# A change to a kernel

A Trainium2 kernel in raw Bass. Each change is traced through the code before it is run; then its result is given, and at the end why.

## The inputs

From the reference program:

~~~python
kernel_name = 'mk_seq_postln_d1_jaxref_r4_f3a9bd'
_drawn_inputs = setup_inputs
def setup_inputs(seed: int=0):
    np.random.seed(seed)
    _w = jnp.asarray
    def _L0_attn_setup():
        import jax, jax.numpy as jnp
        import numpy as np
        B, L, D = (2, 512, 256)
        H = 16
        DH = D // H
        def rope_tables(seq_len, dim):
            inv_freq = 1.0 / 10000.0 ** (jnp.arange(0, dim, 2, dtype=jnp.float32) / dim)
            t = jnp.arange(seq_len, dtype=jnp.float32)
            freqs = jnp.outer(t, inv_freq)
            emb = jnp.concatenate([freqs, freqs], -1)
            return (jnp.cos(emb), jnp.sin(emb))
        def rotate_half(x):
            x1, x2 = (x[..., :x.shape[-1] // 2], x[..., x.shape[-1] // 2:])
            return jnp.concatenate([-x2, x1], axis=-1)
        key = jax.random.key(seed)
        k1, k2, k3 = jax.random.split(key, 3)
        x = jax.random.normal(k1, (B, L, D), dtype=jnp.float32)
        Wqkv = jax.random.normal(k2, (D, 3 * D), dtype=jnp.float32) / np.sqrt(D)
        Wo = jax.random.normal(k3, (D, D), dtype=jnp.float32) / np.sqrt(D)
        return {'x': x, 'Wqkv': Wqkv, 'Wo': Wo}
    _L0_attn_in = _L0_attn_setup()
    def _L0_ffn_setup():
        import jax, jax.numpy as jnp
        import numpy as np
        D, H, O, E, TOPK = (256, 1024, 256, 8, 2)
        B, S = (4, 256)
        key = jax.random.key(seed)
        ks = jax.random.split(key, 12)
        std = 0.02
        return {'hidden_states': jax.random.normal(ks[0], (B, S, D), dtype=jnp.float32), 'norm_weight': jnp.ones((D,), dtype=jnp.float32), 'router_w': jax.random.normal(ks[1], (E, D), dtype=jnp.float32) * std, 'sw1': jax.random.normal(ks[2], (D, H), dtype=jnp.float32) * (1.0 / np.sqrt(D)), 'sb1': jnp.zeros((H,), dtype=jnp.float32), 'sw2': jax.random.normal(ks[3], (H, O), dtype=jnp.float32) * (1.0 / np.sqrt(H)), 'sb2': jnp.zeros((O,), dtype=jnp.float32), 'ew1': jax.random.normal(ks[4], (E, D, H), dtype=jnp.float32) * (1.0 / np.sqrt(D)), 'eb1': jnp.zeros((E, H), dtype=jnp.float32), 'ew2': jax.random.normal(ks[5], (E, H, O), dtype=jnp.float32) * (1.0 / np.sqrt(H)), 'eb2': jnp.zeros((E, O), dtype=jnp.float32)}
    _L0_ffn_in = _L0_ffn_setup()
    _d = {'L0_attn_x': _L0_attn_in['x'], 'L0_attn_Wqkv': _L0_attn_in['Wqkv'], 'L0_attn_Wo': _L0_attn_in['Wo'], 'L0_ffn_norm_weight': _L0_ffn_in['norm_weight'], 'L0_ffn_router_w': _L0_ffn_in['router_w'], 'L0_ffn_sw1': _L0_ffn_in['sw1'], 'L0_ffn_sb1': _L0_ffn_in['sb1'], 'L0_ffn_sw2': _L0_ffn_in['sw2'], 'L0_ffn_sb2': _L0_ffn_in['sb2'], 'L0_ffn_ew1': _L0_ffn_in['ew1'], 'L0_ffn_eb1': _L0_ffn_in['eb1'], 'L0_ffn_ew2': _L0_ffn_in['ew2'], 'L0_ffn_eb2': _L0_ffn_in['eb2']}
    _x0 = _d['L0_attn_x']
    _d['L0_attn_x'] = jax.random.normal(jax.random.fold_in(jax.random.key(seed), 1), (8, 512, 256), dtype=_x0.dtype)
    del _x0
    return _d
def setup_inputs(seed=0):
    import zlib
    import numpy as np
    out = dict(_drawn_inputs(seed))
    spreads = {'L0_ffn_norm_weight': (1.0, 0.2),
     'L0_ffn_sb1': (0.0, 0.1),
     'L0_ffn_sb2': (0.0, 0.1),
     'L0_ffn_eb1': (0.0, 0.1),
     'L0_ffn_eb2': (0.0, 0.1)}
    factors = {}
    for name, (base, spread) in spreads.items():
        noise = np.random.default_rng([zlib.crc32(name.encode()), seed]).standard_normal(out[name].shape)
        drawn = base * np.exp(spread * noise) if base else spread * noise
        out[name] = jnp.asarray(drawn.astype(out[name].dtype))
    for name, factor in factors.items():
        out[name] = (out[name] * factor).astype(out[name].dtype)
    return out
~~~

## The kernel

This version passes the check below. Parts that the changes do not touch are left out, as marked.

~~~python
from contextlib import ExitStack
import concourse.bass as bass
from concourse import mybir
import numpy as np
F32 = mybir.dt.float32
F32R = mybir.dt.float32r
BF16 = mybir.dt.bfloat16
U32 = mybir.dt.uint32
I32 = mybir.dt.int32
ALU = mybir.AluOpType
# ... lines 11 to 16 stand in the diff
    def sb(self, name, shape, dt):
        return self.ctx.enter_context(self.nc.sbuf_tensor(f"{self.tag}_{name}", shape, dt))
    def ps(self, name, shape, dt):
        return self.ctx.enter_context(self.nc.psum_tensor(f"{self.tag}_{name}", shape, dt))
    def sem(self, name):
        return self.ctx.enter_context(self.nc.semaphore(f"{self.tag}_{name}"))
def attention(nc, xT, Wqkv, rope_cos, rope_sin, attn_out, slots_x, norm):
    D, T = xT.shape
    DH, L = rope_cos.shape[2], P * rope_cos.shape[1]
    H = D // DH
    B = T // L
    NT = L // P
# ... lines 29 to 38 left out
    FIRST = 1
    PASSES = (NG - FIRST - 1) // BODY
    HEAD = FIRST
    QK_LEAD, V_LEAD = 6, 4
# ... lines 43 to 53 left out
    with ExitStack() as ctx:
# ... lines 55 to 92 left out
        s_xh, s_xl = a.sem("x_hi"), a.sem("x_lo")
# ... lines 94 to 125 left out
        def wait(eng, it, s, v, per_group):
            if it is None and v <= 0:
                return
            assert v > 0, (v, s)
            eng.wait_ge(s, at(it, v, per_group))
        def groups(eng, period, after_loop=None, passes=PASSES):
# ... lines 132 to 150 left out
        def _(sp):
# ... lines 152 to 159 left out
            slots = slots_x.rearrange("(p r) d -> p (r d)", p=P)
# ... lines 161 to 180 left out
            def period(p, it):
                if (p + QK_LEAD) % NT == 0 and valid((p + QK_LEAD) // NT + 2, B):
                    load_x((p + QK_LEAD) // NT + 2, it)
                if p >= NT and p % NT == 0:
                    store_out(p // NT - 1, it)
                if valid(p + 1, NG):
                    place_max(p + 1, it)
                if p == NG - NT + 1:
                    sp.wait_ge(s_zero, zeroed)
                    sp.wait_ge(s_const, 2)
                    for b in range(B - 1):
                        if b >= B - 3:
                            sp.wait_ge(s_ost[b % 2], 16 * (b // 2 + 1))
                        norm.load_attention(sp, attn_out, b)
# ... lines 195 to 199 left out
        def _(pool):
# ... lines 201 to 218 left out
            def period(p, it):
                tile = p + QK_LEAD
                if not valid(tile, NT * B):
                    return
                b, t = tile // NT, tile % NT
                st = terms(stack, b, t)
                wait(pool, it, s_qrd, tile + 1, 1)
                pool.tensor_tensor(rr[:, :], rc[:, :], rs[:, :], ALU.add).then_inc(s_rr, 1)
                wait(pool, it, s_p1, tile + 1, 1)
                pool.tensor_tensor(heads_of(r1), heads_of(rr), st[:, :, 0, :], ALU.subtract).then_inc(s_r1, 1)
                wait(pool, it, s_p2, tile + 1, 1)
                pool.tensor_tensor(st[:, 0:H, 5, :], heads_of(r1)[:, 0:H], st[:, 0:H, 4, :], ALU.subtract).then_inc(s_p3, 1)
                wait(pool, it, s_p3, tile + 1, 1)
                pool.tensor_tensor(st[:, H:, 2, :], heads_of(r1)[:, H:], st[:, H:, 4, :], ALU.subtract).then_inc(s_qsp, 1)
                if t == NT - 1 and valid(tile + 1, NT * B):
                    x_lo(b + 1, it)
            groups(pool, period)
        @block.tensor
        def _(pe):
# ... lines 238 to 266 left out
            QK, OUT, MAX, VALUE = range(4)
            def take_psX(p, use, it):
                if it is not None:
                    last = {QK: (s_vev, p + V_LEAD, 1), OUT: (s_qrd, p + QK_LEAD + 1, 1),
# ... lines 271 to 298 left out
            def project(tile, c, it, value):
# ... lines 300 to 305 left out
                rows = slice(t * P, (t + 1) * P)
# ... lines 307 to 311 left out
            def period(p, it):
# ... lines 313 to 334 left out
        def _(act):
# ... lines 336 to 373 left out
            def period(p, it):
                for u in range(U):
                    n = p * U + u
                    if u == SPLIT_X and (p + QK_LEAD + 1) % NT == 0 and valid(p + QK_LEAD + 1, NT * B):
                        x_hi((p + QK_LEAD + 1) // NT, it)
                    if valid(n, NG * U):
                        exps(n, it)
                    k = n + T_LEAD
                    if valid(k // 4, NG * G) and k % 4 == 2:
                        copy_head(k // 4, it)
                    if u == COPY_OUT and valid(p - 1, NG):
                        copy_out(p - 1, it)
                    if u == COPY_V and valid(p + V_LEAD, NT * B):
                        copy_v(p + V_LEAD, it)
                    if u == SPREAD and valid(p + QK_LEAD - 1, NT * B):
                        spread(p + QK_LEAD - 1, it)
            groups(act, period)
        @block.vector
        def _(dve):
            LINKS = 4
            done = [0]
            def link(ins):
                ins.then_inc(s_dve, 1)
                done[0] += 1
# ... lines 398 to 467 left out
            dve.tensor_tensor(xl[:, 0], xt[:, 0], xh[:, 0].bitcast(F32), ALU.subtract).then_inc(s_xl, 1)
            dve.wait_ge(s_init, 8)
            dve.wait_ge(s_tab, 32)
            def period(p, it):
# ... lines 472 to 487 left out
                        copy_max(p + 1, it)
# ... lines 489 to 495 stand in the diff
        self.acc = a.sb("acc", [P, T // P, D], F32)
        self.s_at = [a.sem(f"attention_loaded{b}") for b in range(T // L)]
        self.NT = L // P
    def load_attention(self, sp, attn, b):
        src = attn.rearrange("(b t p) d -> b p t d", t=self.NT, p=P)
        sp.dma_start(self.acc[:, b * self.NT:(b + 1) * self.NT, :], src[b]).then_inc(self.s_at[b], 16)
def norm_and_route(nc, x, attn, Wo, norm_w, router_wT, sw1, sb1c, sw2, sb2, rows, given, m):
    T, D = attn.shape
    DC, NT = D // P, given.NT
    E = router_wT.shape[1]
    NB = T // (NT * P)
    TILES = NB * NT
    SWP = DC * sw1.shape[1] // 512
    SPLIT_FROM = 6
    with ExitStack() as ctx:
# ... lines 511 to 515 left out
        nw = a.sb("nw", [P, D], F32)
# ... lines 517 to 521 left out
        sd = a.sb("sd", [P, 4, 4], F32)
# ... lines 523 to 536 left out
        s_y = a.sem("residual_added")
# ... lines 538 to 543 left out
        s_xw = a.sem("x1_weighted")
        s_row = a.sem("normed")
# ... lines 546 to 552 left out
        def _(sp):
# ... lines 554 to 559 left out
            for b in range(NB):
                if b >= 2:
                    sp.wait_ge(s_y, NT * (b - 1))
# ... lines 563 to 572 left out
        def _(pool):
# ... lines 574 to 579 left out
            )):
                step().then_inc(s_id, 1)
                pool.wait_ge(s_id, k + 1)
            pool.wait_ge(s_w, 32)
# ... lines 584 to 590 stand in the diff
                    pool.tensor_tensor(m.sw_lo[q // SWP][:, q % SWP, :], sw[q // SWP][:, q % SWP, :],
                                       m.sw_hi[q // SWP][:, q % SWP, :].bitcast(F32), ALU.subtract).then_inc(s_swl, 1)
            pool.wait_ge(s_xw, TILES)
# ... lines 594 to 643 left out
        def _(act):
            act.wait_ge(s_id, 4)
            for slot in range(SLOTS):
                turn, dev, rms, scale, norm, route = stages(slot, (0, 2, 3, 5, 6, 7))
# ... lines 648 to 657 left out
                if dev is not None:
                    i = dev
                    act.wait_ge(s_var, i + 1)
                    act.activation(sd[:, i % 4, 0:1], mv[:, i % 4, 1:2], ACT.Sqrt, bias=eps[:, 0:1]).then_inc(s_sd, 1)
                if rms is not None:
                    i = rms
                    act.wait_ge(s_ms, i + 1)
                    act.activation(sd[:, i % 4, 2:3], ms[:, i % 4, :], ACT.Sqrt, bias=eps[:, 1:2]).then_inc(s_rms, 1)
                if scale is not None:
# ... lines 667 to 673 stand in the diff
                    act.activation(m.rowsT[:, :, i * P:(i + 1) * P], psN[i % 2][:, 0:D].rearrange("p (c q) -> p c q", c=DC),
                                   ACT.Copy).then_inc(s_ncp, 1)
                if route is not None:
# ... lines 677 to 680 left out
        def _(dve):
            done = [0]
            def link(ins):
                ins.then_inc(s_dve, 1)
                done[0] += 1
                dve.wait_ge(s_dve, done[0])
            for slot in range(SLOTS):
                proj, dev, rms = stages(slot, (1, 3, 4))
                if dev is not None:
# ... lines 690 to 692 left out
                    dve.tensor_scalar(m.acc[:, i, :], y[:, i % 4, :], mv[:, i % 4, 0:1], sd[:, i % 4, 1:2],
                                      ALU.subtract, ALU.mult).then_inc(s_x1, 1)
                    dve.scalar_tensor_tensor(ms[:, i % 4, :], mv[:, i % 4, 1:2], sd[:, i % 4, 1:2], sd[:, i % 4, 1:2],
                                             ALU.mult, ALU.mult).then_inc(s_ms, 1)
# ... lines 697 to 710 left out
class Nth:
    def __init__(self, k, it=None, base=0):
        self.k, self.it, self.base = k, it, base
        self.parity = k % 2
        self.n = k if it is None else k + it * 2
    def is_number(self, n):
        return self.it is None and self.k == n
    def next(self):
        return Nth(self.k + 1, self.it)
    def before(self):
        return Nth(self.k - 1, self.it)
    def wait(self, eng, s, per, off):
        v = per * self.k + off
        if self.it is None:
            if v > 0:
                eng.wait_ge(s, v)
        else:
            assert v + 2 * per > 0
            eng.wait_ge(s, v + self.it * (2 * per))
class Shared:
    def __init__(self, a, m, first, buffers=1):
        self.m, self.first, self.buffers = m, first, buffers
        self.DC, self.D = m.rowsT.shape[1], m.acc.shape[2]
        self.HC = m.sb1.shape[1]
# ... lines 735 to 743 left out
        self.up_done = a.sem("up")
# ... lines 745 to 760 left out
    def up(self, pe, n, first=0, last=None):
# ... lines 762 to 783 left out
    def hidden_lo(self, eng, n, h):
        n.wait(eng, self.relu_done, self.HC, h + 1)
        hh, hl = self.hidden_of(n)
        eng.tensor_tensor(hl[:, h, :], self.h32[:, h % 4, :], hh[:, h, :].bitcast(F32),
                          ALU.subtract).then_inc(self.lo_ready, 1)
    def down(self, pe, n, part=0, parts=1):
# ... lines 790 to 794 left out
        for step in range(part * steps, (part + 1) * steps):
            r, h = divmod(step, self.HC)
            if r == 0:
                n.wait(pe, self.lo_ready, self.HC, h + 1)
            ps, rows = self.psD[n.parity][:, r, :], slice(r * P, (r + 1) * P)
# ... lines 800 to 804 left out
    def add(self, dve, n):
# ... lines 806 to 816 stand in the diff
    with ExitStack() as ctx:
        a = Steps(nc, ctx, "shr")
# ... lines 819 to 824 stand in the diff
        both = a.sb("both", [P, TILES, E], F32)
        top = a.sb("top", [P, 2, TILES], F32)
        kt = a.sb("kt", [P, TILES], F32)
# ... lines 828 to 836 left out
        past = a.sb("past", [P, NL, E], F32)
        tef = a.sb("tef", [P, NL], F32)
        shared = Shared(a, m, 0)
# ... lines 840 to 845 stand in the diff
        s_bias = a.sem("bias_added")
        s_slot = a.sem("slots")
        s_tile = a.sem("tile_experts")
        s_sc = [a.sem(f"rows_scattered{i}") for i in range(2)]
# ... lines 850 to 853 left out
        first = mk[:, E + MOST + NL:E + MOST + NL + TILES]
        assert marks.shape[1] == E + MOST + NL + TILES
        block = ctx.enter_context(nc.Block())
# ... lines 857 to 872 stand in the diff
            def do(n):
                shared.up(pe, n)
                if n.is_number(RANK_AFTER):
# ... lines 876 to 879 left out
                    pe.matmul(psC[:, 0:TILES * E], ones[:, :], flat, start=True, stop=True).then_inc(s_rank, 1)
# ... lines 881 to 893 left out
        def _(dve):
            done = [0]
            def link(ins):
                ins.then_inc(s_dve, 1)
                done[0] += 1
                dve.wait_ge(s_dve, done[0])
# ... lines 900 to 922 left out
            def place():
# ... lines 924 to 940 left out
                dve.tensor_copy(m.slot[:, :, :], spot[:, :, :]).then_inc(s_slot, 1)
# ... lines 942 to 946 left out
            def add_bias(n, j):
                n.wait(dve, shared.added, 1, -1 if j == 0 else 0)
                some = m.acc[:, bass.ds(n.n * 4 + (2 * j - 8), 2), :]
                dve.tensor_tensor(some, some, m.sb2[:, :].unsqueeze(1).to_broadcast([P, 2, m.sb2.shape[1]]), ALU.add).then_inc(s_bias, 1)
            def do(n):
                for h in range(shared.HC):
                    if h % 2 == 1:
                        shared.hidden_hi(dve, n, h, POOLED)
# ... lines 955 to 992 stand in the diff
        E, D, HID = ew1.shape
        self.last = E - 1
        self.w1 = [a.sb("w1_0", [P, D // P, HID], F32)]
        self.w2 = [a.sb("w2_0", [P, HID // P, D], F32)]
        self.b1 = a.sb("b1", [P, 2, HID // P], F32)
        self.b2 = a.sb("b2", [P, 2, D], F32)
        self.s_w1 = [a.sem(f"w1_loaded{i}") for i in range(2)]
        self.s_w2 = [a.sem(f"w2_loaded{i}") for i in range(2)]
        self.s_b1 = [a.sem(f"b1_loaded{i}") for i in range(2)]
        self.s_b2 = [a.sem(f"b2_loaded{i}") for i in range(2)]
        self.sources = ew1, eb1c, ew2, eb2
# ... lines 1004 to 1006 left out
    def load_w1(self, sp, k, e):
        src = self.sources[0]
        sp.dma_start(self.w1[k][:, :, :], src[bass.ds(e, 1)].rearrange("o (c p) h -> p (o c) h", p=P)).then_inc(self.s_w1[k], 16)
    def load_b1(self, sp, k, e):
        sp.dma_start(self.b1[:, k, :], self.sources[1][bass.ds(e, 1)].rearrange("o p h -> p (o h)")).then_inc(self.s_b1[k], 16)
    def load_w2(self, sp, k, e):
        src = self.sources[2]
        sp.dma_start(self.w2[k][:, :, :], src[bass.ds(e, 1)].rearrange("o (c p) d -> p (o c) d", p=P)).then_inc(self.s_w2[k], 16)
    def load_b2(self, sp, k, e):
        sp.dma_start(self.b2[:, k, :], self.sources[3][bass.ds(e, 1), :].to_broadcast([P, self.b2.shape[2]])).then_inc(self.s_b2[k], 16)
    def load_first(self, sp, m):
# ... lines 1018 to 1027 stand in the diff
    RT = LT // P
    WP = HC // 2
    assert NL % 2 == 1 and RT * D == 512 and DC * LT == 512
    with ExitStack() as ctx:
        a = Steps(nc, ctx, "exp")
        weights.add_second(a)
        ident = a.sb("ident", [P, P], F32)
        w1h = a.sb("w1h", [P, DC, HID], F32R)
# ... lines 1036 to 1042 stand in the diff
        hl = a.sb("hl", [P, HC, LT], F32R)
        ys = a.sb("ys", [P, 2, RT, D], F32)
        psT = a.ps("psT", [P, DC, LT], F32)
# ... lines 1046 to 1051 stand in the diff
        s_w1h, s_w1l = a.sem("w1_hi"), a.sem("w1_lo")
        s_w2h, s_w2l = a.sem("w2_hi"), a.sem("w2_lo")
        s_up = a.sem("up")
        s_rel = a.sem("relu")
        s_hh, s_hl = a.sem("hidden_hi"), a.sem("hidden_lo")
        s_dn = a.sem("down")
# ... lines 1058 to 1075 stand in the diff
                v = per_tile * self.n + off
                if self.it is None:
                    if v > 0:
# ... lines 1079 to 1085 stand in the diff
                    if v > 0:
# ... lines 1087 to 1110 stand in the diff
                        weights.load_w1(sp, t.k, expert_of(t))
                if late.exists() and not (late.it is None and late.n == 0):
                    e = expert_of(late)
                    late.wait(sp, s_rel, HC, -HC)
                    weights.load_b1(sp, late.k, e)
                    late.wait(sp, s_w2l, WP, -WP)
                    weights.load_w2(sp, late.k, e)
            for n in range(5):
                step(Tile(n))
# ... lines 1120 to 1138 stand in the diff
            pool.memset(ident[:, :], 0.0).then_inc(s_id, 1)
            pool.wait_ge(s_id, 1)
            pool.affine_select(out=ident[:, :], in_=ident[:, :], compare_op=ALU.not_equal, fill=1.0,
                               base=0, pattern=[[-1, P]], channel_multiplier=1).then_inc(s_id, 1)
            def w2_lo(t, q):
# ... lines 1144 to 1155 stand in the diff
            def turn(t):
                t.wait_pair(pe, s_x, 16, 1)
                t.wait(pe, s_xl, 1, 0)
# ... lines 1159 to 1161 left out
                ins.then_inc(s_tr, 1)
            def down(t, h):
                if h == 0:
                    t.wait(pe, s_y, 1, -1)
# ... lines 1166 to 1168 left out
                for r in range(RT):
                    ps, rows = psD[t.k][:, r, :], slice(r * P, (r + 1) * P)
# ... lines 1171 to 1175 left out
            def up(t, h):
# ... lines 1177 to 1188 left out
            def period(t):
                nxt, ahead = t.plus(1), t.plus(2)
                for h in range(HC):
                    if t.exists():
                        down(t, h)
                    if nxt.exists():
                        up(nxt, h)
                    if h == 1 and ahead.exists():
                        turn(ahead)
# ... lines 1198 to 1200 left out
        def _(act):
# ... lines 1202 to 1215 left out
            def relu(t, q):
                if q == 0:
                    t.wait_pair(act, s_b1, 16, 1)
                t.wait(act, s_up, HC, 2 * q + 2)
# ... lines 1220 to 1222 left out
            def period(t):
                up, ahead = t.plus(1), t.plus(2)
                for q in range(WP):
                    if up.exists():
                        relu(up, q)
                    if q == 1 and ahead.exists():
                        rows_hi(ahead)
                    if ahead.exists():
                        w1_hi(ahead, q)
                    if up.exists():
                        w2_hi(up, q)
# ... lines 1234 to 1236 left out
            periods(act, period)
        @block.vector
# ... lines 1239 to 1244 stand in the diff
                dve.tensor_tensor(w1_piece(w1l, q), w1_piece(w1[t.k], q), w1_piece(w1h, q).bitcast(F32),
                                  ALU.subtract).then_inc(s_w1l, 1)
            def hidden_hi(t, q):
                t.wait(dve, s_rel, HC, 2 * q + 2)
                dve.tensor_copy(hh[:, 2 * q:2 * q + 2, :], psU[q][:, :, :]).then_inc(s_hh, 1)
            def hidden_lo(t, q):
                t.wait(dve, s_hh, WP, q + 1)
                dve.tensor_tensor(hl[:, 2 * q:2 * q + 2, :], psU[q][:, :, :], hh[:, 2 * q:2 * q + 2, :].bitcast(F32),
# ... lines 1253 to 1259 stand in the diff
            def period(t):
                was, up, ahead = t.plus(-1), t.plus(1), t.plus(2)
                for q in range(WP):
                    if up.exists():
                        hidden_hi(up, q)
                    if q == 0 and was.exists():
                        output(was)
                    if q >= 1 and ahead.exists():
                        w1_lo(ahead, q - 1)
                    if up.exists():
                        hidden_lo(up, q)
                    if q == 1 and ahead.exists():
# ... lines 1272 to 1290 stand in the diff
        mv = a.sb("mv", [P, R, 2], F32)
# ... lines 1292 to 1299 stand in the diff
        s_o = a.sem("normed")
        s_y = a.sem("summed")
# ... lines 1302 to 1317 stand in the diff
            def link(ins):
                ins.then_inc(s_dve, 1)
                done[0] += 1
                dve.wait_ge(s_dve, done[0])
            dve.memset(eps[:, :], 1e-5).then_inc(s_eps, 1)
            shared.rows_lo(dve, Nth(0))
# ... lines 1324 to 1336 stand in the diff
                if slot >= 2:
                    j = slot - 2
                    r = j % R
                    dve.wait_ge(s_sd, j + 1)
# ... lines 1341 to 1349 stand in the diff
                    shared.add(dve, Nth(n - 2))
# ... lines 1351 to 1359 left out
        def _(act):
            shared.rows_hi(act, Nth(0))
            act.wait_ge(s_eps, 1)
            for slot in range(TILES + 3):
# ... lines 1364 to 1369 left out
                if 1 <= slot <= TILES:
                    i = slot - 1
                    act.wait_ge(s_var, i + 1)
                    act.activation(sd[:, i % R, 0:1], mv[:, i % R, 1:2], ACT.Sqrt, bias=eps[:, 0:1]).then_inc(s_sd, 1)
                if slot >= 3:
# ... lines 1375 to 1377 left out
                    if j >= R:
                        act.wait_ge(s_st[r], 16 * (j // R))
# ... lines 1380 to 1386 stand in the diff
                sp.wait_ge(s_st[r], 16 * (TILES // R))
class Carried:
    def __init__(self, nc, ctx, acc, T, D, E, HID, list_tile):
# ... lines 1390 to 1394 left out
        self.acc = acc
# ... lines 1396 to 1412 left out
        self.gate = a.sb("gate", [P, 2, n], F32)
# ... lines 1414 to 1437 stand in the diff
    from concourse.bass_utils import run_bass_kernel_spmd
    x = np.asarray(L0_attn_x)
    B, L, D = x.shape
    T = B * L
    x2 = np.ascontiguousarray(x.reshape(T, D))
    E, _, HID = L0_ffn_ew1.shape
    DH, LT = 16, 256
# ... lines 1445 to 1450 left out
    tri = np.triu(np.ones((P, P), np.float32), 1)
    lists = (2 * T + E * (LT - 1)) // LT
    marks = np.concatenate([
# ... lines 1454 to 1459 stand in the diff
        "Wqkv": np.asarray(L0_attn_Wqkv),
        "rope_cos": by_tile(np.cos(angles)),
# ... lines 1462 to 1470 left out
        "eb1c": np.ascontiguousarray(np.asarray(L0_ffn_eb1).reshape(E, HID // P, P).transpose(0, 2, 1)),
        "ew2": np.asarray(L0_ffn_ew2),
# ... lines 1473 to 1478 stand in the diff
    out = nc.dram_tensor("out", (T, D), F32, kind="ExternalOutput").ap()
# ... lines 1480 to 1482 left out
~~~

## The check

Each version is built for the chip and then run in the instruction-level simulator with its race detector on. The run must end, and the outputs must be finite and agree with the reference within bounds. A version can fail by a data race, a semaphore race, a deadlock, NaN or inf, wrong values, a read of memory that it has not written, or a refusal by the build. The simulator fills memory that was never written with NaN and refuses most reads of bytes that still belong to an earlier tile.

## Change 1, to the kernel above

~~~diff
--- before.py
+++ after.py
@@ -11,6 +11,8 @@
 ACT = mybir.ActivationFunctionType
 AX_X = mybir.AxisListType.X
 P = 128
+HOME = 4
+SPARE = 4 * P
 class Steps:
     def __init__(self, nc, ctx, tag):
         self.nc, self.ctx, self.tag = nc, ctx, tag
@@ -489,7 +491,7 @@
             def after_loop():
                 done[0] += LINKS * BODY * (PASSES - 1)
             groups(dve, period, after_loop)
-EARLY_BLOCKS = 10
+EARLY_BLOCKS = 11
 class NormInputs:
     def __init__(self, nc, ctx, T, L, D):
         a = Steps(nc, ctx, "pre")
@@ -584,7 +586,7 @@
             pool.wait_ge(s_sw, 64)
             for i in range(TILES):
                 pool.wait_ge(s_x1, i + 1)
-                pool.tensor_tensor(rows[:, i, :], m.acc[:, i, :], nw[:, :], ALU.mult).then_inc(s_xw, 1)
+                pool.tensor_tensor(rows[:, i, 0:D], m.acc[:, i, :], nw[:, :], ALU.mult).then_inc(s_xw, 1)
                 if SPLIT_FROM - 5 <= i < SPLIT_FROM - 5 + 4 * SWP and (i - SPLIT_FROM + 5) % 2 == 0:
                     q = (i - SPLIT_FROM + 5) // 2
                     pool.wait_ge(s_swh, q + 1)
@@ -667,7 +669,7 @@
                     i = scale
                     act.wait_ge(s_irms, i + 1)
                     act.wait_ge(s_xw, i + 1)
-                    act.activation(rows[:, i, :], rows[:, i, :], ACT.Identity, scale=sd[:, i % 4, 3:4]).then_inc(s_row, 1)
+                    act.activation(rows[:, i, 0:D], rows[:, i, 0:D], ACT.Identity, scale=sd[:, i % 4, 3:4]).then_inc(s_row, 1)
                 if norm is not None:
                     i = norm
                     act.wait_ge(s_ntr, i + 1)
@@ -806,11 +808,13 @@
         n.wait(dve, self.down_done, 1, 1)
         acc = self.m.acc[:, bass.ds(n.n * 2 + self.first, 2), :]
         dve.tensor_tensor(acc, self.psD[n.parity][:, :, :], acc, ALU.add).then_inc(self.added, 1)
-def shared_and_dispatch(nc, tri, marks, slots_x, rows, weights, m):
+def shared_and_dispatch(nc, tri, marks, homes, slots_x, rows, weights, m):
     TILES, E = m.logits.shape[1], m.logits.shape[2]
     NB = m.early_blocks
     RANK_AFTER = 1
     POOLED = 2
+    LOOPED = (NB - 1) // 2 * 2
+    BIASED = TILES // 4
     LT = m.list_tile
     NL = m.tile_expert.shape[1]
     MOST = TILES * P // LT
@@ -819,6 +823,7 @@
         trs = a.sb("trs", [P, P], F32)
         ones = a.sb("ones", [P, P], F32)
         mk = a.sb("mk", [P, marks.shape[1]], F32)
+        home = a.sb("home", [P, 2, TILES], F32)
         prb = a.sb("prb", [P, TILES, E], F32)
         key = a.sb("key", [P, TILES, E], F32)
         oh = a.sb("oh", [P, 2, TILES, E], F32)
@@ -840,6 +845,8 @@
         psR = a.ps("psR", [P, 512], F32)
         psC = a.ps("psC", [P, 512], F32)
         s_k = a.sem("constants")
+        s_home = a.sem("homes_loaded")
+        s_put = a.sem("homes_put")
         s_sig = a.sem("probabilities")
         s_both = a.sem("experts_marked")
         s_rank = a.sem("ranks")
@@ -857,16 +864,17 @@
         @block.sync
         def _(sp):
             sp.dma_start(mk[:, :], marks).then_inc(s_k, 16)
+            sp.dma_start(home[:, :, :], homes[:, SPARE // P:].rearrange("p (k t) -> p k t", k=2)).then_inc(s_home, 16)
             sp.dma_start(trs[:, :], tri).then_inc(s_k, 16)
             sp.wait_ge(s_tile, 1)
             weights.load_first(sp, m)
         def run(eng, blocks):
             for n in range(POOLED):
                 blocks(Nth(n))
-            with eng.Fori(1, NB // 2 - 1) as it:
+            with eng.Fori(1, LOOPED // 2) as it:
                 for k in range(2):
                     blocks(Nth(k, it))
-            for n in range(NB - 2, NB):
+            for n in range(LOOPED, NB):
                 blocks(Nth(n))
         @block.tensor
         def _(pe):
@@ -955,38 +963,53 @@
                     shared.hidden_lo(dve, n, h)
                 if not n.is_number(NB - 1):
                     shared.rows_lo(dve, n.next())
-                add_bias(n, 0)
-                n.wait(dve, s_bias, 2, -3)
+                biased = n.it is not None or n.k < POOLED + BIASED
+                if biased:
+                    add_bias(n, 0)
+                    n.wait(dve, s_bias, 2, -3)
                 shared.add(dve, n.before())
-                add_bias(n, 1)
-            assert 2 * (NB - 2) == TILES // 2
+                if biased:
+                    add_bias(n, 1)
             shared.rows_lo(dve, Nth(0))
             choose()
             shared.rows_lo(dve, Nth(1))
             shared.rows_lo(dve, Nth(2))
             shared.add(dve, Nth(0))
             place()
-            with dve.Fori(1, NB // 2 - 1) as it:
+            with dve.Fori(1, LOOPED // 2) as it:
                 for k in range(2):
                     do(Nth(k, it))
-            for n in range(NB - 2, NB):
+            for n in range(LOOPED, NB):
                 do(Nth(n))
-            dve.wait_ge(s_bias, 2 * (NB - 2))
+            dve.wait_ge(s_bias, 2 * BIASED)
             shared.add(dve, Nth(NB - 1))
         @block.gpsimd
         def _(pool):
             for n in range(POOLED):
                 for h in range(shared.HC):
                     shared.hidden_lo(pool, Nth(n), h)
-            pool.wait_ge(s_slot, 1)
-            for i in range(TILES):
-                for k in range(2):
-                    if i >= 1:
-                        pool.wait_ge(s_sc[k], 16 * i)
+            D = m.acc.shape[2]
+            pool.memset(rows[:, :, D:], 0.0).then_inc(s_put, 1)
+            pool.wait_ge(s_home, 16)
+            pool.wait_ge(s_put, 1)
+            per_sem = TILES // 2 * 16
+            for k in range(2):
+                if k == 0:
+                    pool.tensor_copy(rows[:, :, D], home[:, k, :]).then_inc(s_put, 1)
+                    pool.wait_ge(s_slot, 1)
+                else:
+                    for j in range(2):
+                        pool.wait_ge(s_sc[j], per_sem)
+                    pool.tensor_copy(rows[:, :, D], home[:, k, :]).then_inc(s_put, 1)
+                pool.wait_ge(s_put, k + 2)
+                for i in range(TILES):
+                    landed = k * per_sem + 16 * (i // 2)
+                    if landed:
+                        pool.wait_ge(s_sc[i % 2], landed)
                     pool.indirect_dma_start(slots_x, bass.IndirectOffsetOnAxis(ap=m.slot[:, k, i:i + 1], axis=0),
-                                            rows[:, i, :], None).then_inc(s_sc[k], 16)
+                                            rows[:, i, :], None).then_inc(s_sc[i % 2], 16)
             for k in range(2):
-                pool.wait_ge(s_sc[k], 16 * TILES)
+                pool.wait_ge(s_sc[k], 2 * per_sem)
 class ExpertWeights:
     def __init__(self, nc, ctx, ew1, eb1c, ew2, eb2):
         a = Steps(nc, ctx, "ew")
@@ -1018,10 +1041,10 @@
         e = sp.value_load(m.tile_expert[0:1, 0:1], min_val=0, max_val=self.last)
         for load in (self.load_w1, self.load_b1, self.load_w2, self.load_b2):
             load(sp, 0, e)
-def experts(nc, slots_x, weights, slots_y, m):
+def experts(nc, slots_x, weights, homes, rows_y, m):
     w1, w2, b1, b2 = weights.w1, weights.w2, weights.b1, weights.b2
     s_w1, s_w2, s_b1, s_b2 = weights.s_w1, weights.s_w2, weights.s_b1, weights.s_b2
-    D, HID = slots_x.shape[1], w1[0].shape[2]
+    D, HID = rows_y.shape[1], w1[0].shape[2]
     DC, HC = D // P, HID // P
     LT = m.list_tile
     NL = m.tile_expert.shape[1]
@@ -1036,7 +1059,9 @@
         w1l = a.sb("w1l", [P, DC, HID], F32R)
         w2h = a.sb("w2h", [P, HC, D], F32R)
         w2l = a.sb("w2l", [P, HC, D], F32R)
-        xs = a.sb("xs", [P, 2, RT, D], F32)
+        xs = a.sb("xs", [P, 2, RT, slots_x.shape[1]], F32)
+        home = a.sb("home", [P, 4, RT], U32)
+        spare = a.sb("spare", [P, 2, RT], F32)
         xh = a.sb("xh", [P, 2, DC, LT], F32R)
         xl = a.sb("xl", [P, 2, DC, LT], F32R)
         hh = a.sb("hh", [P, HC, LT], F32R)
@@ -1046,6 +1071,7 @@
         psU = [a.ps(f"psU{i}", [P, 2, LT], F32) for i in range(WP)]
         psD = [a.ps(f"psD{i}", [P, RT, D], F32) for i in range(2)]
         s_id = a.sem("identity")
+        s_spare = a.sem("spare_loaded")
         s_x = [a.sem(f"rows_loaded{i}") for i in range(2)]
         s_tr = a.sem("rows_turned")
         s_xh, s_xl = a.sem("rows_hi"), a.sem("rows_lo")
@@ -1058,18 +1084,17 @@
         s_y = a.sem("outputs")
         s_st = [a.sem(f"stored{i}") for i in range(2)]
         x_tile = slots_x.rearrange("(n r p) d -> n p r d", r=RT, p=P)
-        y_tile = slots_y.rearrange("(n r p) d -> n p r d", r=RT, p=P)
         def w1_piece(t, q):
             return t[:, :, q * 2 * P:(q + 1) * 2 * P]
         def w2_piece(t, q):
             return t[:, 2 * q:2 * q + 2, :]
         class Tile:
-            def __init__(self, n, it=None):
-                self.n, self.it = n, it
+            def __init__(self, n, it=None, step=2):
+                self.n, self.it, self.step = n, it, step
                 self.k = n % 2
-                self.j = n if it is None else n + it * 2
+                self.j = n if it is None else n + it * step
             def plus(self, d):
-                return Tile(self.n + d, self.it)
+                return Tile(self.n + d, self.it, self.step)
             def exists(self):
                 return self.it is not None or 0 <= self.n < NL
             def wait(self, eng, s, per_tile, off):
@@ -1079,7 +1104,7 @@
                         eng.wait_ge(s, v)
                 else:
                     assert v > 0
-                    eng.wait_ge(s, v + self.it * (2 * per_tile))
+                    eng.wait_ge(s, v + self.it * (self.step * per_tile))
             def wait_pair(self, eng, s, per_use, uses):
                 v = per_use * (self.n // 2 + uses)
                 if self.it is None:
@@ -1087,24 +1112,20 @@
                         eng.wait_ge(s[self.k], v)
                 else:
                     assert v > 0
-                    eng.wait_ge(s[self.k], v + self.it * per_use)
+                    eng.wait_ge(s[self.k], v + self.it * (self.step // 2 * per_use))
         block = ctx.enter_context(nc.Block())
         @block.sync
         def _(sp):
-            def store(t):
-                sp.dma_start(y_tile[bass.ds(t.j, 1)].rearrange("o p r d -> p (o r) d"), ys[:, t.k]).then_inc(s_st[t.k], 16)
+            sp.dma_start(spare[:, :, :], homes[:, 0:2 * RT].rearrange("p (k r) -> p k r", k=2)).then_inc(s_spare, 16)
             def expert_of(t):
                 return sp.value_load(m.tile_expert[0:1, bass.ds(t.j, 1)], min_val=0, max_val=weights.last)
             def step(t):
-                late, out, was = t.plus(-1), t.plus(-3), t.plus(-5)
-                if was.exists():
-                    was.wait(sp, s_y, 1, 1)
-                    store(was)
+                late, out = t.plus(-1), t.plus(-3)
                 if out.exists() and not (out.it is None and out.n == 0):
                     out.wait(sp, s_y, 1, -1)
                     weights.load_b2(sp, out.k, expert_of(out))
                 if t.exists():
-                    t.wait(sp, s_tr, 1, -1)
+                    t.wait(sp, s_xl, 1, -1)
                     sp.dma_start(xs[:, t.k], x_tile[bass.ds(t.j, 1)].rearrange("o p r d -> p (o r) d")).then_inc(s_x[t.k], 16)
                     if not (t.it is None and t.n == 0):
                         t.wait(sp, s_w1l, WP, -WP)
@@ -1120,19 +1141,17 @@
             with sp.Fori(0, (NL - 5) // 2) as it:
                 for n in (5, 6):
                     step(Tile(n, it))
-            for n in range(NL, NL + 5):
+            for n in range(NL, NL + 3):
                 step(Tile(n))
-            for k in range(2):
-                sp.wait_ge(s_st[k], 16 * ((NL + 1 - k) // 2))
-        LOOP = (3, NL - 2)
-        assert (LOOP[1] - LOOP[0]) % 2 == 0
-        def periods(eng, period):
-            for n in range(-1, LOOP[0]):
+        FIRST, LAST = 3, NL - 2
+        def periods(eng, period, step=2):
+            passes = (LAST - FIRST) // step
+            for n in range(-1, FIRST):
                 period(Tile(n))
-            with eng.Fori(0, (LOOP[1] - LOOP[0]) // 2) as it:
-                for n in range(LOOP[0], LOOP[0] + 2):
-                    period(Tile(n, it))
-            for n in range(LOOP[1], NL):
+            with eng.Fori(0, passes) as it:
+                for n in range(FIRST, FIRST + step):
+                    period(Tile(n, it, step))
+            for n in range(FIRST + passes * step, NL):
                 period(Tile(n))
         @block.gpsimd
         def _(pool):
@@ -1144,12 +1163,25 @@
                 t.wait(pool, s_w2h, WP, q + 1)
                 pool.tensor_tensor(w2_piece(w2l, q), w2_piece(w2[t.k], q), w2_piece(w2h, q).bitcast(F32),
                                    ALU.subtract).then_inc(s_w2l, 1)
+            def scatter(t):
+                for r in range(RT):
+                    pool.indirect_dma_start(rows_y, bass.IndirectOffsetOnAxis(ap=home[:, t.n % 4, r:r + 1], axis=0),
+                                            ys[:, t.k, r, :], None).then_inc(s_st[t.k], 16)
             def period(t):
-                up = t.plus(1)
+                was, up = t.plus(-1), t.plus(1)
                 for q in range(WP):
+                    if q == 1 and was.exists():
+                        was.wait(pool, s_y, 1, 1)
                     if up.exists():
                         w2_lo(up, q)
-            periods(pool, period)
+                    if q == 1 and was.exists():
+                        scatter(was)
+            periods(pool, period, 4)
+            last = Tile(NL - 1)
+            last.wait(pool, s_y, 1, 1)
+            scatter(last)
+            for k in range(2):
+                pool.wait_ge(s_st[k], 16 * RT * ((NL + 1 - k) // 2))
         @block.tensor
         def _(pe):
             pe.wait_ge(s_id, 2)
@@ -1239,6 +1271,8 @@
         def _(dve):
             def rows_lo(t):
                 t.wait(dve, s_xh, 1, 1)
+                t.wait_pair(dve, s_st, 16 * RT, -1)
+                dve.tensor_tensor(home[:, t.n % 4, :], xs[:, t.k, :, D], spare[:, t.k, :], ALU.max)
                 dve.tensor_tensor(xl[:, t.k], psT[:, :, :], xh[:, t.k].bitcast(F32), ALU.subtract).then_inc(s_xl, 1)
             def w1_lo(t, q):
                 t.wait(dve, s_w1h, WP, q + 1)
@@ -1253,7 +1287,7 @@
                                   ALU.subtract).then_inc(s_hl, 1)
             def output(t):
                 t.wait_pair(dve, s_b2, 16, 1)
-                t.wait_pair(dve, s_st, 16, 0)
+                t.wait_pair(dve, s_st, 16 * RT, 0)
                 t.wait(dve, s_dn, 1, 1)
                 dve.tensor_tensor(ys[:, t.k], psD[t.k][:, :, :], b2[:, t.k, :].unsqueeze(1).to_broadcast([P, RT, D]),
                                   ALU.add).then_inc(s_y, 1)
@@ -1272,19 +1306,22 @@
                         rows_lo(ahead)
                 if ahead.exists():
                     w1_lo(ahead, WP - 1)
+            dve.wait_ge(s_spare, 16)
             rows_lo(Tile(0))
             for q in range(WP):
                 w1_lo(Tile(0), q)
-            periods(dve, period)
+            periods(dve, period, 4)
             output(Tile(NL - 1))
-def combine(nc, slots_y, out, m):
+def combine(nc, rows_y, out, m):
     T, D = out.shape
     TILES = T // P
-    R, RG = 8, 8
+    R, QT, RQ = 8, 4, 3
+    QUADS = TILES // QT
     NB = TILES // 2 - m.early_blocks
+    AHEAD = 2
     with ExitStack() as ctx:
         a = Steps(nc, ctx, "out")
-        g = a.sb("g", [P, RG, 2, D], F32)
+        g = a.sb("g", [P, RQ, 2, QT, D], F32)
         y = a.sb("y", [P, R, D], F32)
         o = a.sb("o", [P, R, D], F32)
         st = a.sb("st", [P, R, 6], F32)
@@ -1292,8 +1329,9 @@
         sd = a.sb("sd", [P, R, 3], F32)
         shared = Shared(a, m, 2 * m.early_blocks, buffers=2)
         eps = a.sb("eps", [P, 1], F32)
-        s_g = [a.sem(f"gathered{i}") for i in range(RG)]
+        s_g = [a.sem(f"outputs_loaded{i}") for i in range(RQ)]
         s_eps = a.sem("eps_set")
+        s_y1 = a.sem("second_added")
         s_var = a.sem("variance")
         s_sd = a.sem("deviation")
         s_nm = a.sem("mean_scaled")
@@ -1302,16 +1340,17 @@
         s_st = [a.sem(f"stored{i}") for i in range(R)]
         s_dve = a.sem("vector_chain")
         block = ctx.enter_context(nc.Block())
+        def wait_outputs(eng, i):
+            q = i // QT
+            if i % QT == 0:
+                eng.wait_ge(s_g[q % RQ], 32 * (q // RQ + 1))
         @block.gpsimd
         def _(pool):
-            for i in range(TILES):
-                if i >= RG:
-                    pool.wait_ge(s_y, i - RG + 1)
-                if i >= 2:
-                    pool.wait_ge(s_g[(i - 2) % RG], 32 * ((i - 2) // RG + 1))
-                for k in range(2):
-                    pool.indirect_dma_start(g[:, i % RG, k, :], None, slots_y,
-                                            bass.IndirectOffsetOnAxis(ap=m.slot[:, k, i:i + 1], axis=0)).then_inc(s_g[i % RG], 16)
+            for slot in range(TILES + 2):
+                n, h = divmod(2 * (slot - 1), shared.HC)
+                if 0 <= n < NB:
+                    shared.hidden_lo(pool, Nth(n), h)
+                    shared.hidden_lo(pool, Nth(n), h + 1)
         @block.vector
         def _(dve):
             done = [0]
@@ -1324,13 +1363,14 @@
             for slot in range(TILES + 2):
                 if slot < TILES:
                     i, r = slot, slot % R
-                    dve.wait_ge(s_g[i % RG], 32 * (i // RG + 1))
+                    wait_outputs(dve, i)
                     if i >= R:
                         dve.wait_ge(s_o, i - R + 1)
                     if i >= shared.first:
                         Nth((i - shared.first) // 2).wait(dve, shared.added, 1, 1)
-                    link(dve.scalar_tensor_tensor(y[:, r, :], g[:, i % RG, 0, :], m.gate[:, 0, i:i + 1], m.acc[:, i, :], ALU.mult, ALU.add))
-                    dve.scalar_tensor_tensor(y[:, r, :], g[:, i % RG, 1, :], m.gate[:, 1, i:i + 1], y[:, r, :], ALU.mult, ALU.add).then_inc(s_y, 1)
+                    here = g[:, i // QT % RQ, :, i % QT, :]
+                    link(dve.scalar_tensor_tensor(y[:, r, :], here[:, 0, :], m.gate[:, 0, i:i + 1], m.acc[:, i, :], ALU.mult, ALU.add))
+                    dve.scalar_tensor_tensor(y[:, r, :], here[:, 1, :], m.gate[:, 1, i:i + 1], y[:, r, :], ALU.mult, ALU.add).then_inc(s_y, 1)
                     dve.wait_ge(s_y, i + 1)
                     link(dve.bn_stats(st[:, r, :], y[:, r, :]))
                     dve.bn_aggr(mv[:, r, :], st[:, r, :]).then_inc(s_var, 1)
@@ -1341,9 +1381,6 @@
                     link(dve.reciprocal(sd[:, r, 1:2], sd[:, r, 0:1]))
                     dve.scalar_tensor_tensor(sd[:, r, 2:3], mv[:, r, 0:1], -1.0, sd[:, r, 1:2], ALU.mult, ALU.mult).then_inc(s_nm, 1)
                 n, h = divmod(2 * (slot - 1), shared.HC)
-                if 0 <= n < NB:
-                    shared.hidden_lo(dve, Nth(n), h)
-                    shared.hidden_lo(dve, Nth(n), h + 1)
                 if h == 2 and 0 <= n and n + 1 < NB:
                     shared.rows_lo(dve, Nth(n + 1))
                 if h == 0 and 2 <= n <= NB + 1:
@@ -1380,7 +1417,18 @@
                     act.activation(o[:, r, :], y[:, r, :], ACT.Identity, bias=sd[:, r, 2:3], scale=sd[:, r, 1:2]).then_inc(s_o, 1)
         @block.sync
         def _(sp):
+            y_quad = rows_y[SPARE:].rearrange("(k q t p) d -> k q p t d", k=2, t=QT, p=P)
+            def load(q):
+                if q >= RQ:
+                    sp.wait_ge(s_y, QT * (q - RQ + 1))
+                for k in range(2):
+                    sp.dma_start(g[:, q % RQ, k], y_quad[k, q]).then_inc(s_g[q % RQ], 16)
+            for q in range(RQ):
+                load(q)
             for i in range(TILES):
+                q = (i - 1) // QT + RQ
+                if i >= 1 and (i - 1) % QT == QT - 1 and q < QUADS:
+                    load(q)
                 sp.wait_ge(s_o, i + 1)
                 sp.dma_start(out[i * P:(i + 1) * P, :], o[:, i % R, :]).then_inc(s_st[i % R], 16)
             for r in range(R):
@@ -1414,24 +1462,24 @@
         self.slot = a.sb("slot", [P, 2, n], U32)
         self.tile_expert = a.sb("tile_expert", [P, lists], I32)
 def layer(nc, x, xT, Wqkv, rope_cos, rope_sin, Wo, norm_w, router_wT, sw1, sb1c, sw2, sb2,
-          ew1, eb1c, ew2, eb2, tri, marks, out):
+          ew1, eb1c, ew2, eb2, tri, marks, homes, out):
     T, D = x.shape
     E = ew1.shape[0]
     LT = 256
     slots = (2 * T + E * (LT - 1)) // LT * LT
     attn = nc.dram_tensor("attn_rows", (T, D), F32, kind="Internal").ap()
-    slots_x = nc.dram_tensor("slots_x", (slots, D), F32, kind="Internal").ap()
-    slots_y = nc.dram_tensor("slots_y", (slots, D), F32, kind="Internal").ap()
+    slots_x = nc.dram_tensor("slots_x", (slots, D + HOME), F32, kind="Internal").ap()
+    rows_y = nc.dram_tensor("rows_y", (SPARE + 2 * T, D), F32, kind="Internal").ap()
     with ExitStack() as ctx:
         given = NormInputs(nc, ctx, T, P * rope_cos.shape[1], D)
         attention(nc, xT, Wqkv, rope_cos, rope_sin, attn, slots_x, given)
         m = Carried(nc, ctx, given.acc, T, D, E, sw1.shape[1], LT)
         weights = ExpertWeights(nc, ctx, ew1, eb1c, ew2, eb2)
-        with nc.sbuf_tensor("all_rows", [P, T // P, D], F32) as rows:
+        with nc.sbuf_tensor("all_rows", [P, T // P, D + HOME], F32) as rows:
             norm_and_route(nc, x, attn, Wo, norm_w, router_wT, sw1, sb1c, sw2, sb2, rows, given, m)
-            shared_and_dispatch(nc, tri, marks, slots_x, rows, weights, m)
-        experts(nc, slots_x, weights, slots_y, m)
-        combine(nc, slots_y, out, m)
+            shared_and_dispatch(nc, tri, marks, homes, slots_x, rows, weights, m)
+        experts(nc, slots_x, weights, homes, rows_y, m)
+        combine(nc, rows_y, out, m)
 def kernel(L0_attn_x, L0_attn_Wqkv, L0_attn_Wo, L0_ffn_norm_weight, L0_ffn_router_w, L0_ffn_sw1, L0_ffn_sb1,
            L0_ffn_sw2, L0_ffn_sb2, L0_ffn_ew1, L0_ffn_eb1, L0_ffn_ew2, L0_ffn_eb2):
     import concourse.bacc as bacc
@@ -1454,6 +1502,7 @@
         np.arange(E, 0, -1), LT * np.arange(T // LT), np.arange(lists), np.arange(T // P) > 0,
     ]).astype(np.float32)
     marks = np.ascontiguousarray(np.broadcast_to(marks, (P, marks.size)))
+    homes = np.ascontiguousarray(np.arange(SPARE + 2 * T, dtype=np.float32).reshape(-1, P).T)
     arrays = {
         "x": x2,
         "xT": np.ascontiguousarray(x2.T),
@@ -1473,6 +1522,7 @@
         "eb2": np.asarray(L0_ffn_eb2),
         "tri": tri,
         "marks": marks,
+        "homes": homes,
     }
     nc = bacc.Bacc("TRN2", target_bir_lowering=False, num_devices=1)
     args = [nc.dram_tensor(n, v.shape, mybir.dt.from_np(v.dtype), kind="ExternalInput").ap() for n, v in arrays.items()]
~~~

### Trace

1. Hunks in order.
   - HOME=4 and SPARE=512 are new. EARLY_BLOCKS goes from 10 to 11.
   - `rows` widens to 260 columns, and its three D-wide uses become `0:D`.
   - `shared_and_dispatch` gains `home`, `s_home`, `s_put`, LOOPED and BIASED. Scatters run choice by choice with `s_sc[i % 2]`.
   - `experts` gets wider `xs`, new `home`, `spare` and `s_spare`, Tile steps of 4, and a Pool scatter to `rows_y` in place of the SP store. The `xs` reload waits on `s_xl`.
   - `combine` loads `g` in quads by plain DMA from SP, and `hidden_lo` moves from Vector to Pool.
   - `layer` and `kernel` size `slots_x` at 260, `rows_y` at 8704 rows, and add `homes`.

2. Constants: T=4096, TILES=32, D=256, HC=8, WP=4, RT=2, NL=10232//256=39. `homes` has 8704 values, so it is [128, 68] with `homes[p,c] = 128c+p`. Columns 0..3 are the spare rows and columns 4..67 split as k=2, t=32. The shape of `home` in dispatch matches.

3. Block counts at NB=11. LOOPED = 10//2*2 = 10. Blocks 0 and 1 run first, `Fori(1, 5)` gives n=2..9, then n=10 runs. No block is lost.
   Bias: blocks 2..9 are biased (`n.k < 10`), and tiles `4n-8 ..` run from 0 to 31, each once. At n=9 Vector waits for `s_bias` 15. At n=10 there is no bias wait; `add(9)` touches tiles 18 and 19, biased at n=6, which 15 covers. The last `add(10)` touches tiles 20 and 21, biased at n=7, after a wait for 16 = 2*BIASED. Increments total 16.

4. Dispatch scatter. The memset takes `s_put` to 1, the k=0 copy to 2 (wait 2), the k=1 copy to 3 (wait 3). The cross-core danger on Pool that the Trainium skill's GPSIMD page gives is met by these waits.
   per_sem = 256. At k=0, i=2 waits for `s_sc[0]` 16, and i=31 waits for `s_sc[1]` 240. Column D is rewritten only after both semaphores reach 256, so no k=0 transfer still reads it. At k=1, i=0 waits for 256 and i=31 for 496. The end waits for 512. One transfer per semaphore is in flight, so no partial count can mislead.

5. Is every byte of a 260-wide source row written? `pool.memset(rows[:, :, D:], 0.0)` fills columns 256..259 and the `0:D` writes fill the rest in the previous block. Yes.

6. Does the zero fill of `slots_x` cover the new width? `slots` is now 78*260 = 20280 wide per partition, against 19968. The chunking lines are left out, so whether a tail remains cannot be read here. This is an open risk.

7. Home values. An empty slot has 0, so `max(0, spare)` gives a row below 512; a real slot has at least 512 and wins. Values stay below 8704, exact in fp32, and convert to U32. The spare rows differ by k, r and p. Tiles n and n+2 share them, but `output(n+2)` waits for `s_st` at 32*((n+2)//2), which is after scatter n.

8. Tile loops. Pool and Vector use step 4: 34//4 = 8 passes, n=3..34, then 35..38 statically. PE and ACT use 17 passes of 2 for 3..36, then 37 and 38. In the loop `t.n % 4` equals j % 4 because the step is 4, and `self.k` holds too. `wait` adds 4*per_tile per pass, and `wait_pair` adds 2*per_use. Both are right.

9. Can `home` be overwritten under a scatter? Tile n waits `32*(n//2-1)`. For n=5 that is 32 on `s_st[1]`, meaning tile 1 is done; slot 1 is the one reused. For n=36 it is 544 = 17 uses, tiles 0..32. Could tile n-2 fill this count early? Its scatter follows `output(n-2)`, which waited for n-4 in full, so no. In-loop assertions: n=5 gives 32, and output n=2 gives 32, both positive.

10. Who orders the uncounted Vector write of `home` before Pool? The next instruction increments `s_xl`, and much later `output` increments `s_y`, which Pool awaits. The Vector queue is strict FIFO by the skill's queue notes, and many instructions lie between. The read of `xs[:, t.k, :, D]` follows `s_xh`, whose chain goes through the transposes that waited on `s_x`. Its overwrite now waits on `s_xl`, where tile n waits n-1, so `rows_lo(n-2)` is past. The old `s_tr` wait would not have covered this read; the new one does. `spare` is covered by `dve.wait_ge(s_spare, 16)`.

11. Cycle check. `rows_lo(n)` runs in Vector period n-2 and needs scatter n-4, in Pool period n-3. That scatter needs `output(n-4)`, in Vector period n-3 before `rows_lo(n-1)`, plus `w2_lo(n-2)` pieces 0 and 1, whose w2 load SP issues in step n-1, which needs `xl(n-3)` from period n-5. All point backwards.
    SP now ends at step 41: out=38, late=38, so `load_b2(38)` still happens. Final Pool waits are 32*20 and 32*19; even tiles number 20 and odd 19. Matched.

12. `combine` loads. `y_quad` has k=2, q=8, t=4, p=128 over 8192 rows, agreeing with the home order. Quad 3 waits for `s_y` 4, and quad 7 is issued at i=20 after `s_y` 20, when quads 0..4 are consumed. Vector waits 32 per use at i%4==0 and needs quad q at i=4q, while SP issues it at i=4(q-2). No cycle. `here[:, 0, :]` is [P, D]. Every home row was written by some tile, since each token choice owns a slot.

13. Shared blocks in `combine`: NB=5, first=22. Pool covers n=0..4 in slots 1..20. `add(4)` comes at slot 25, before tile 30 needs it. `hidden_lo` touches `h32`, `hh` and `hl`, which Pool already reads and writes in dispatch, so they are in SBUF. Its only wait is `relu_done`. No Vector `hidden_hi` stands before the removed calls, so `hh` did not come from Vector order there. The remaining waits in `rows_lo` and the PE `down` are left out in part; `lo_ready` still gets 8 per block, now from Pool alone.

14. Space. `g` grows from 16 to 24 KiB. Carried tensors (acc, rowsT, shared weights) are near 96 KiB, expert weights 16, `g`, `y` and `o` 40, and shared buffers about 44, near 200 KiB with small tensors against about 208 usable. The exact total has hidden lines, but room remains. `rows` adds 512 bytes.

15. Operands. No Pool instruction takes PSUM. The U32 output of `max` is in SBUF. The indirect offset is [P, 1], as in the older scatter, and rows within one scatter are unique.

16. Weighing. No printed line yields a fault. The riskiest new access is the scatter's read of `home[:, t.n % 4]`, closed by `t.wait_pair(dve, s_st, 16 * RT, -1)` and by `was.wait(pool, s_y, 1, 1)`. What remains is the unseen zero-fill chunking and the unseen waits behind the moved `hidden_lo`. The forecast is that the version should pass.

Verdict before the run: it passes the check (chance of passing: 80 in 100).

### Result

The version passed the check. It also gave the right result on a Trainium2 chip.

## Why change 1 passed

A near version read memory that it had not written, or went out of bounds:

~~~text
RuntimeError: Attempt to read data for sbuf tensor all_rows (id: 47) accessed memory that's potentially conflicting with
  - att_stack (line 19, 
~~~

From that version to this one (the hunks that bear on the fault; 13 others are left out):

~~~diff
--- before.py
+++ after.py
@@ -988,16 +989,18 @@
                 for h in range(shared.HC):
                     shared.hidden_lo(pool, Nth(n), h)
+            D = m.acc.shape[2]
+            pool.memset(rows[:, :, D:], 0.0).then_inc(s_put, 1)
             pool.wait_ge(s_home, 16)
-            D = m.acc.shape[2]
+            pool.wait_ge(s_put, 1)
             per_sem = TILES // 2 * 16
             for k in range(2):
                 if k == 0:
-                    pool.tensor_copy(rows[:, :, D].bitcast(U32), home[:, k, :]).then_inc(s_put, 1)
+                    pool.tensor_copy(rows[:, :, D], home[:, k, :]).then_inc(s_put, 1)
                     pool.wait_ge(s_slot, 1)
                 else:
                     for j in range(2):
                         pool.wait_ge(s_sc[j], per_sem)
-                    pool.tensor_copy(rows[:, :, D].bitcast(U32), home[:, k, :]).then_inc(s_put, 1)
-                pool.wait_ge(s_put, k + 1)
+                    pool.tensor_copy(rows[:, :, D], home[:, k, :]).then_inc(s_put, 1)
+                pool.wait_ge(s_put, k + 2)
                 for i in range(TILES):
                     landed = k * per_sem + 16 * (i // 2)
~~~

The easiest place to break was the three pad columns. `all_rows` is now `[P, T // P, D + HOME]`, 260 columns. The product and the scaling write only `0:D`, the home copy writes only column 256, but the scatter sends the whole `rows[:, i, :]`. Columns 257 to 259 have one writer: `pool.memset(rows[:, :, D:], 0.0).then_inc(s_put, 1)`. The wait `pool.wait_ge(s_put, 1)` orders it before the home copy, which overwrites column 256, and `pool.wait_ge(s_put, k + 2)` orders that copy before the scatters.

The near version lacked the memset. Its message names a read of `all_rows` whose bytes may still belong to `att_stack`. It does not print the reading instruction; likely it is the first scatter. The other printed differences (the dropped `.bitcast(U32)`, the place of `D` and the `s_put` counts) write none of those three columns; the 13 other hunks are not printed.

The rule comes from the check's text and the message: most reads of bytes still belonging to an earlier tile are refused. The experts' load copies all 260 columns into `xs`, but the only printed compute read of `xs` takes column `D`, and the transposes' lines are left out. The stale pads would probably not have changed the output on a chip; not run.

The other new risk, reuse of `home`, is held by `t.wait_pair(dve, s_st, 16 * RT, -1)`: tile 5 waits for 32 on `s_st[1]`, the scatters of tile 1.

The trace in hindsight. The forecast was right. Step 5 decided it: it asked who writes all 260 columns and named the memset, the line whose absence broke the near version.

Step 11 is false in one place: "SP now ends at step 41: out=38, late=38". At step 41 `late` is tile 40, which does not exist; `late` is 38 at step 39. Its conclusion about `load_b2(38)` stands.

Step 6 rested on left-out chunking lines, step 13 on left-out waits around `hidden_lo`, and step 14 on a partly estimated sum. The pass shows that the build found space and that neither gap broke this run. Step 16 ranked the `home` reuse as the riskiest access, while the near version shows the pads were where it actually broke.

To carry over. When a tile is widened for a side value and a later transfer moves the whole row, check that every added column, padding included, has a writer ordered before that transfer.
